# A change to a kernel

A Trainium2 kernel in raw Bass. Each change is traced through the code before it is run; then its result is given, and at the end why.

## The inputs

From the reference program:

~~~python
kernel_name = 'mk_flamingo_gated_d1_seqx_r4_231fa4'
~~~

The reference program's inputs, by name, type and shape:

~~~text
x: float32 [8, 512, 256]
ctx_1024: float32 [8, 512, 256]
g_xattn: float32 [1]
g_ffn: float32 [1]
L0_xattn_Wq: float32 [256, 256]
L0_xattn_Wkv: float32 [256, 512]
L0_xattn_Wout: float32 [256, 256]
L0_xattn_bout: float32 [256]
L0_ffn_w_red: float32 [256, 16]
L0_ffn_wg: float32 [8, 16]
L0_ffn_w1: float32 [8, 256, 1024]
L0_ffn_b1: float32 [8, 1024]
L0_ffn_w2: float32 [8, 1024, 256]
L0_ffn_b2: float32 [8, 256]
~~~

## The kernel

This version passes the check below. Parts that the changes do not touch are left out, as marked.

~~~python
from contextlib import ExitStack
import concourse.bass as bass
from concourse import mybir
F32 = mybir.dt.float32
BF16 = mybir.dt.bfloat16
I32 = mybir.dt.int32
U32 = mybir.dt.uint32
ALU = mybir.AluOpType
ACT = mybir.ActivationFunctionType
AX = mybir.AxisListType
P = 128
B, T, D = 8, 512, 256
TM = 512
KEYS = TM + T
HEADS, DH = 16, 16
QUADS = 4
HQ = HEADS // QUADS
CH = 8
PK = 16 * 2 * HQ
NB = T // P
KB = KEYS // P
KC = D // P
HALVES = 2
COLS = T + KEYS
# ... lines 25 to 31 left out
E, FF, GD = 8, 1024, 16
FC = FF // P
TOK = B * T
WIDE = KC * 2 * FF
# ... lines 36 to 40 left out
FIRST_TABLE = 18
TILES = 39
U = 4
NOTOK = 1 << 20
# ... lines 45 to 50 stand in the diff
        self.sem, self.base, self.n = sem, base, 0
    def add(self, ins, k=1):
        ins.then_inc(self.sem, k)
        self.n += k
        return ins
    def wait(self, eng):
        eng.wait_ge(self.sem, self.base + self.n)
class Ring:
    def __init__(self, depth, before, names):
        self.depth, self.before = depth, before
# ... lines 61 to 65 left out
    def bank(self, kind, *name):
        return self.at[kind][name] % self.depth
    def count(self, b, kind, *name):
        return self.start(b, kind[0]) + self.at[kind][name] + 1
# ... lines 70 to 76 left out
def peel(count, body):
    for p in range(count):
        body(p)
def wait(eng, sem, value):
    if not isinstance(value, int) or value > 0:
        eng.wait_ge(sem, value)
# ... lines 83 to 85 left out
def row_products(pe, c, ar, ps, q, h, i):
    nk = TM + (i + 1) * P
    mine = ar.qs[q][0:SROWS, h, i * P:(i + 1) * P]
    pe.matmul(ps[:, 0:TM], mine, ar.ks[q][0:SROWS, h, 0:TM], start=True, stop=True)
    pe.matmul(ps[:, TM:nk], mine, ar.ks[q][0:SROWS, h, TM:nk], start=True, stop=False)
    return pe.matmul(ps[:, nk - P:nk], c["identb"][:], c["mask_q"][:], start=False, stop=True)
def row_maximum(dve, c, ps, q, h, i):
    return dve.tensor_reduce(c[f"nm{q % 2}"][:, i, h:h + 1], ps[:, 0:TM + (i + 1) * P], AX.X, ALU.max, negate=True)
class Arena:
    def __init__(self, s, nc, c):
        NQ, NK, NV = HQ * T, HQ * KEYS, KB * HQ * 32 * 2
# ... lines 97 to 119 left out
def project(nc, c, ar, x, ctx, wq, wkv, parts_d, v_d, before):
    with ExitStack() as s:
        def sb(name, shape, dt):
            return s.enter_context(nc.sbuf_tensor(name, shape, dt))
        def sem(name):
            return s.enter_context(nc.semaphore(name))
# ... lines 126 to 142 left out
        w_in = sem("w_in")
        x_in = [sem(f"x_in{p}") for p in range(2)]
        stat_done, mean_done, var_done, rstd_done, norm_done = (
            sem(n) for n in ("stat_done", "mean_done", "var_done", "rstd_done", "norm_done"))
        tr_done, tr_out = sem("tr_done"), sem("tr_out")
        qk_done, first_out, rest_out, second_out, third_out = (
            sem(n) for n in ("qk_done", "first_out", "rest_out", "second_out", "third_out"))
        v_done, v_out = sem("v_done"), sem("v_out")
        ones_set = sem("ones_set")
        passed_pool, passed_dve = sem("passed_pool1"), sem("passed_dve1")
        part_st, v_st = ar.part_st, ar.v_st
        early_done, early_read = sem("early_done"), sem("early_read")
# ... lines 155 to 170 left out
        def load(sp, b, p):
# ... lines 172 to 181 left out
        with nc.Block() as block:
# ... lines 183 to 276 left out
            def _(act):
                def columns(b, p, t):
                    act.wait_ge(tr_done, 4 * b + t + 1)
                    half, k = t // 2, t % 2
                    act.activation(xcT[p][:, k, half * 512:(half + 1) * 512], psT[t % 2], ACT.Copy).then_inc(tr_out, 1)
# ... lines 282 to 288 left out
                def second(i, p, u):
                    b, hf, k = 2 * i + p, u // 3, ORDER[u % 3]
                    act.wait_ge(rest_out, UN * b + u + 1)
                    act.activation(part[p][hf][:, 1, k * 512:(k + 1) * 512], rest[u % 2][:], ACT.Copy).then_inc(second_out, 1)
# ... lines 293 to 318 left out
            def _(pe):
                def columns(i, p, t):
# ... lines 321 to 325 left out
                    wait(pe, tr_out, 4 * b + t - 1)
# ... lines 327 to 330 left out
                def body(i, p, last):
                    b = 2 * i + p
                    after = (i + p, 1 - p)
                    pe.wait_ge(tr_out, 4 * b + 2)
                    for u in range(UN):
                        hf, k = u // 3, ORDER[u % 3]
                        if u == 1:
                            pe.wait_ge(tr_out, 4 * b + 4)
                        wait(pe, rest_out, UN * b + u - 2)
                        for kc in range(KC):
                            w = wq_s[:, kc, hf * P:(hf + 1) * P] if k == 0 else wkv_s[:, kc, hf * P:(hf + 1) * P]
                            cols = slice(TM, KEYS) if k == 0 else slice((k - 1) * 512, k * 512)
                            ins = pe.matmul(psQ[u % 3], w, xcT[p][:, kc, cols], start=kc == 0, stop=kc == KC - 1)
# ... lines 344 to 350 left out
                    for t in range(4):
                        wait(pe, v_out, 4 * b + t - 1)
                        for n in range(2):
                            for kc in range(KC):
                                ins = pe.matmul(psV[t % 2][:, n, :], xcT[p][:, kc, (2 * t + n) * P:(2 * t + n + 1) * P],
                                                wkv_s[:, kc, D:2 * D], start=kc == 0, stop=kc == KC - 1)
# ... lines 357 to 371 left out
class Tail:
    def __init__(self, s, nc):
        def sb(name, shape, dt):
            return s.enter_context(nc.sbuf_tensor(name, shape, dt))
        def sem(name):
            return s.enter_context(nc.semaphore(name))
        self.raw = [sb(f"raw{p}", [P, T], F32) for p in range(2)]
        self.pk = [sb(f"pk{k}", [P, T], F32) for k in range(KC)]
        self.ot = [sb(f"ot{k}", [P, T], F32) for k in range(KC)]
        self.lc = sb("lc", [P, T // CH], F32)
        self.li = sb("li", [P, T // CH], F32)
        self.xres = sb("xres", [P, NB, D], F32)
        self.row = sb("row", [P, NB, ROW], F32)
        self.st = sb("st2", [P, NB, 6], F32)
        self.mv = sb("mv2", [P, NB, 2], F32)
# ... lines 387 to 393 stand in the diff
        self.ex = sb("ex", [P, NB, E], F32)
        self.esum = sb("esum", [P, NB], F32)
        self.einv = sb("einv", [P, NB], F32)
# ... lines 397 to 400 left out
        self.cumr = sb("cumr", [P, NB, E], F32)
# ... lines 402 to 416 left out
        self.tr = sb("tr", [1, FULL], F32)
        self.tr2 = sb("tr2", [1, FULL], F32)
        self.pk_in = [sem(f"pk_in{p}") for p in range(2)]
        (self.o_out, self.l_inv, self.r_in, self.ot_done, self.xb_done, self.l_in, self.l_st, self.x_in, self.chain, self.ve_done,
         self.rstd_done, self.ex_done, self.hn_done, self.idx_ready, self.row_out, self.step, self.pad_set, self.pad_ready,
         self.pad_out, self.dummy_out, self.table_done, self.passed_pool, self.passed_dve) = (
            sem(n) for n in ("o_out", "l_inv", "r_in", "ot_done", "xb_done", "l_in", "l_st", "xres_in", "chain", "ve_done",
                             "rstd2_done", "ex_done", "hn2_done", "idx_ready", "row_out", "step2", "pad_set", "pad_ready",
                             "pad_out", "dummy_out", "table_done", "passed_pool4", "passed_dve4"))
class Pieces:
    def __init__(self, bank, done, read, count, reused):
        self.bank, self.done, self.read, self.count, self.reused = bank, done, read, count, reused
# ... lines 429 to 441 left out
def spread(sp, tl, inv_d, tb, k):
    sp.wait_ge(tl.l_st, 16 * (tb + 1))
    for h in range(P // DH):
        o = P // DH * k + h
        sp.dma_start(tl.hT[DH * h:DH * (h + 1), k, :], inv_d[o:o + 1, :].to_broadcast([DH, T])).then_inc(tl.r_in, 16)
# ... lines 447 to 452 left out
def divide(pool, c, tl, tb):
    pool.wait_ge(tl.x_in, 16 * (tb + 1))
    pool.tensor_tensor(tl.xres[:], tl.xres[:], c["boutb"][:].unsqueeze(1).to_broadcast([P, NB, D]), ALU.add).then_inc(tl.xb_done, 1)
    pool.wait_ge(tl.r_in, 16 * (P // DH) * KC * (tb + 1))
    for k in range(KC):
        pool.tensor_tensor(tl.ot[k][:], tl.pk[k][:], tl.hT[:, k, :], ALU.mult).then_inc(tl.ot_done, 1)
def scatter(pool, tl, rows_d, tb):
    pool.wait_ge(tl.idx_ready, tb + 1)
    pool.sem_inc(tl.passed_pool, 1)
    for n in range(NB):
        pool.indirect_dma_start(rows_d[:, :], bass.IndirectOffsetOnAxis(ap=tl.slots[n][:, 0:1], axis=0),
                                tl.row[:, n, :], None).then_inc(tl.row_out, 16)
# ... lines 465 to 467 left out
def tail_vector(dve, c, tl, tb, p):
    k = Count(tl.chain, N_T * tb)
    row, lg, lmax, cand, cmin, oh = tl.row, tl.lg, tl.lmax, tl.cand, tl.cmin, tl.oh
    bc = lambda a: a.unsqueeze(2).to_broadcast([P, NB, E])
    bank = lambda j: p.bank(j)[:, 0:NB * E].rearrange("p (n e) -> p n e", e=E)
# ... lines 473 to 487 stand in the diff
    def mean():
        k.wait(dve)
        dve.sem_inc(tl.passed_dve, 1)
# ... lines 491 to 494 left out
    def scalars():
        dve.wait_ge(tl.rstd_done, tb + 1)
        k.wait(dve)
        dve.tensor_copy(row[:, :, D:D + 1], tl.rs[:].unsqueeze(2))
# ... lines 499 to 507 stand in the diff
        k.add(dve.tensor_tensor(tl.dif[:], lg[:], bc(lmax[:]), ALU.subtract))
        assert k.n == C_DIF
        k.add(dve.tensor_tensor(tl.eq[:], lg[:], bc(lmax[:]), ALU.is_equal))
    def candidates():
        k.wait(dve)
        k.add(dve.scalar_tensor_tensor(cand[:], tl.eq[:], -float(E), c["eiota"][:], ALU.mult, ALU.add))
    def least():
        k.wait(dve)
        k.add(dve.tensor_reduce(cmin[:], cand[:], AX.X, ALU.min))
    def one_hot():
# ... lines 518 to 520 left out
    def total():
        dve.wait_ge(tl.ex_done, tb + 1)
        k.add(dve.tensor_reduce(tl.esum[:], tl.ex[:], AX.X, ALU.add))
    def inverse():
        k.wait(dve)
        k.add(dve.reciprocal(tl.einv[:], tl.esum[:]))
    def score():
# ... lines 528 to 538 stand in the diff
        k.add(dve.tensor_reduce(tl.slot[:], tl.pick[:], AX.X, ALU.add))
    def slot_ints():
        k.wait(dve)
        for n in range(NB):
            ins = dve.tensor_copy(tl.slots[n][:], tl.slot[:, n:n + 1])
# ... lines 544 to 570 stand in the diff
        pe.matmul(ps[:, 0:NB * E], c["before"][:], o, start=True, stop=False, skip_group_check=True)
        for m in range(1, NB):
            pe.matmul(ps[:, m * E:NB * E], c["onesb"][:], o[:, 0:(NB - m) * E], start=False, stop=False,
                      skip_group_check=True)
        for m in range(NB):
            ins = pe.matmul(ps[:, NB * E:NB * E + E], c["onesb"][:], o[:, m * E:(m + 1) * E], start=False,
                            stop=m == NB - 1, skip_group_check=True)
# ... lines 578 to 587 stand in the diff
    for n in (2 * half, 2 * half + 1):
        ins = act.activation(tl.xres[:, n, :], tl.row[:, n, 0:D], ACT.Identity, bias=tl.row[:, n, D + 1:D + 2],
                             scale=tl.row[:, n, D:D + 1])
    ins.then_inc(tl.hn_done, 1)
# ... lines 592 to 594 left out
def tile_table(dve, c, tl, k, second):
    n, lo = (TILES - FULL, FULL) if second else (FULL, 0)
    ge, gs = (a[:, 0:n * E].rearrange("p (t e) -> p t e", e=E) for a in (tl.ge, tl.gs))
    te, tr, tr2, tf = tl.te[:, 0:n], tl.tr[:, 0:n], tl.tr2[:, 0:n], c["tf"][:, 0:n]
    took, over = tl.took[:, 0:E], tl.took[:, 1:E + 1]
    def whole():
        k.add(dve.tensor_tensor(tl.cf[:], c["run"][0:1, :], c["base"][0:1, :], ALU.subtract))
# ... lines 602 to 631 left out
    def reached():
        k.wait(dve)
        k.add(dve.tensor_tensor(ge, tf.unsqueeze(2).to_broadcast([1, n, E]),
                                tl.end[:].unsqueeze(1).to_broadcast([1, n, E]), ALU.is_ge))
        k.wait(dve)
        k.add(dve.tensor_reduce(te, ge, AX.X, ALU.add))
        k.add(dve.tensor_tensor(gs, ge, tl.skip[:].unsqueeze(1).to_broadcast([1, n, E]), ALU.mult))
# ... lines 639 to 656 left out
class Feed:
    def __init__(self, s, nc, c, rows_d, w1s_d):
# ... lines 659 to 661 left out
        self.row = [c["W1"][:, lo + 2 * ROW * r:lo + 2 * ROW * (r + 1)].bitcast(F32) for r in range(U)]
        self.row_in = [s.enter_context(nc.semaphore(f"row_in{r}")) for r in range(U)]
        self.own_in = [s.enter_context(nc.semaphore(f"own_in{p}")) for p in range(2)]
    def load_row(self, sp, t, r):
        first_row = sp.value_load(self.c["tile_r"][0:1, bass.ds(t, 1)], min_val=0, max_val=DUMMY)
        sp.dma_start(self.row[r], self.rows_d[bass.ds(first_row, P), :]).then_inc(self.row_in[r], 16)
# ... lines 668 to 671 left out
def attend(nc, c, ar, tl, feed, x, w1, b1, w2, parts_d, v_d, w1s_d, sums_d, inv_d, rows_d):
    N_M = 2
    PRO = 6 * HQ - EARLY
    with ExitStack() as s:
        def sb(name, shape, dt):
            return s.enter_context(nc.sbuf_tensor(name, shape, dt))
        def sem(name):
            return s.enter_context(nc.semaphore(name))
        qs, ks, vq, stk_in, v_in = ar.qs, ar.ks, ar.vq, ar.stk_in, ar.v_in
        pr = [c[f"wide{p}"][:].rearrange("p (h n) -> p h n", h=HQ) for p in range(2)]
        raw, xres = tl.raw, tl.xres
        stage = [sb(f"stage{p}", [P, FF], F32) for p in range(2)]
        w1p = [c["W2"][:, ((E - 1) * KC + k) * 2 * FF:((E - 1) * KC + k + 1) * 2 * FF].rearrange("p (s n) -> p s n", s=2)
               for k in range(KC)]
        nm = [c[f"nm{p}"] for p in range(2)]
        mp = sb("mp", [P, NB, 2, HQ], BF16)
        mT = [sb(f"mT{p}", [MROWS, T], BF16) for p in range(2)]
        b1n = raw[1][0:E * FC, 0:P]
        psA = [s.enter_context(nc.psum_tensor(f"psA{p}", [P, KEYS], F32)) for p in range(2)]
        psS = [s.enter_context(nc.psum_tensor(f"psS{p}", [P, 512], F32)) for p in range(3)]
        psO = s.enter_context(nc.psum_tensor("psO", [P, 512], F32))
        stage_in = [sem(f"stage_in{p}") for p in range(2)]
        w_hi, w_lo = sem("w_hi"), sem("w_lo")
        w1_st = [sem(f"w1_st{k}") for k in range(KC)]
        bias_in = sem("bias_in")
        row_done, row_read = sem("row_done"), sem("row_read")
        col_done, col_read = sem("col_done"), sem("col_read")
        pv_done, cleared = sem("pv_done"), sem("cleared")
        shift_made, shift_in = sem("shift_made"), sem("shift_in")
        passed_sp, passed_pool, passed_dve = sem("passed_sp2"), sem("passed_pool2"), sem("passed_dve2")
# ... lines 702 to 707 left out
        def width(bank):
            kb, q0, at = bank[-1]
            return at + T - q0
        def ahead(q, u, last):
            d = 1 if u < 8 else 2
            if last and q + d >= QUADS:
# ... lines 714 to 721 stand in the diff
                if ahead(q, u, last):
                    yield "max", q, u
                if not first and (q, u) in TAIL_ROW:
                    yield "tail", TAIL_ROW[q, u]
        def col_names(first, last):
            for q, u in STEPS:
# ... lines 728 to 731 left out
                if not first and (q, u) in TAIL_COL:
                    yield "tail", TAIL_COL[q, u]
        rows_r = Ring(2, PRO, row_names)
# ... lines 735 to 744 stand in the diff
            body(0, True, False)
            with eng.Fori(1, B - 1) as b:
                body(b, False, False)
            body(B - 1, False, True)
        with nc.Block() as block:
            @block.sync
            def _(sp):
                def load_x(b):
                    sp.dma_start(xres[:], x[bass.ds(b, 1)].rearrange("a (n p) d -> p (a n) d", p=P)).then_inc(tl.x_in, 16)
                def send_shift(q, read):
                    sp.wait_ge(col_read, read)
                    src = mT[q % 2]
                    sp.dma_start(qs[q][SROWS:SROWS + MROWS, :, :],
                                 src[:].unsqueeze(1).to_broadcast([MROWS, HQ, T])).then_inc(shift_in, 16)
# ... lines 759 to 776 left out
                def body(b, first, last):
                    kind = (first, last)
                    for q in range(QUADS):
                        n = b * QUADS + q
                        bn, qn = (b, q + 3) if q == 0 else (b + 1, q - 1)
                        if q == 0 or not last:
                            wait(sp, col_done, cols_r.start(b, first) if q == 0 else cols_r.count(b, kind, "exp", q - 1, 15, 0))
# ... lines 784 to 786 left out
                        if q == 1 and not first:
                            sp.wait_ge(tl.ot_done, KC * b)
                        if not (first and q == 0):
                            repack(sp, tl, sums_d, n - 1, (q - 1) % QUADS)
                        if q == 0 and not first:
# ... lines 792 to 798 stand in the diff
                            store_w1(b, q - 1)
                        if not (last and q == QUADS - 1):
                            send_shift((q + 1) % QUADS, cols_r.count(b, kind, "shift", q))
                        if q == 0 and not first:
                            store_inverses(sp, tl, inv_d, b - 1)
                            for k in range(KC):
# ... lines 805 to 807 left out
                for k in range(KC):
# ... lines 809 to 816 left out
            def _(pool):
                def clear(b, kind, q, g):
                    for k, at in enumerate((0, 512) if g == 2 else (0, 2 * P)):
                        diagonal = pr[g % 2][:, :, at:at + P]
                        pool.wait_ge(col_read, cols_r.count(b, kind, "exp", q, 4 * g + 3, k if g == 2 else 0))
# ... lines 822 to 839 left out
                def body(b, first, last):
                    kind = (first, last)
                    for q in range(QUADS):
# ... lines 843 to 845 left out
                        elif q in (1, 2):
# ... lines 847 to 863 left out
            def _(dve):
                def maxima(filled, ps, q, h, i):
                    dve.wait_ge(row_done, filled)
                    row_maximum(dve, c, ps, q, h, i).then_inc(row_read, 1)
                def shift(q, n, read, taken):
                    dve.wait_ge(row_read, read)
                    wait(dve, col_done, taken)
# ... lines 871 to 875 left out
                dve.wait_ge(tl.pad_set, 1)
                dve.memset(tl.pad[:, D + 3:D + 4].bitcast(I32), NOTOK).then_inc(tl.pad_set, 1)
                for w in range(PRO):
# ... lines 879 to 886 stand in the diff
                    assert first or len(parts) == len(TAIL_DVE)
                    for q in range(QUADS):
                        for u in range(16):
                            if u == 8 and not (last and q == QUADS - 1):
                                if q > 0:
                                    taken = cols_r.count(b, kind, "shift", q - 1)
                                else:
                                    taken = 1 if first else cols_r.count(b - 1, (False, False), "shift", QUADS - 1)
                                shift(q + 1, b * QUADS + q + 1, rows_r.count(b, kind, "max", q, 7), taken)
                            a = ahead(q, u, last)
                            if a:
                                maxima(rows_r.count(b, kind, "max", q, u), psA[rows_r.bank(kind, "max", q, u)], q + a[0], a[1], a[2])
                            if (q, u) == (0, 12) and not first:
                                inverse_sums(dve, tl, b - 1)
                            if not first:
                                for part, place in zip(parts, TAIL_DVE):
# ... lines 903 to 909 stand in the diff
            @block.scalar
            def _(act):
                act.wait_ge(col_done, 1)
                act.activation(mT[0][:], psS[0][0:MROWS, :], ACT.Copy).then_inc(col_read, 1)
                act.wait_ge(col_done, 2)
                act.activation(c["b1T"][:], psS[1][:, 0:E * FC], ACT.Copy).then_inc(col_read, 1)
                def body(b, first, last):
                    kind = (first, last)
                    for q in range(QUADS):
                        n = b * QUADS + q
                        for g in range(4):
                            for h in range(HQ):
# ... lines 922 to 924 left out
                                for k, bank in enumerate(banks(g)):
                                    act.wait_ge(col_done, cols_r.count(b, kind, "exp", q, u, k))
                                    act.activation(pr[g % 2][:, h, 512 * k:512 * k + width(bank)],
                                                   psS[cols_r.bank(kind, "exp", q, u, k)][:, 0:width(bank)], ACT.Exp).then_inc(col_read, 1)
                                if u == 2 and not (first and q == 0):
# ... lines 930 to 932 left out
                                    act.activation(raw[(q - 1) % 2][:], psO[:], ACT.Copy).then_inc(tl.o_out, 1)
                                if u == SHIFT_AT and not (last and q == QUADS - 1):
                                    qq = (q + 1) % QUADS
                                    act.wait_ge(col_done, cols_r.count(b, kind, "shift", q))
                                    wait(act, shift_in, 16 * n)
                                    act.activation(mT[qq % 2][:], psS[cols_r.bank(kind, "shift", q)][0:MROWS, :], ACT.Copy).then_inc(col_read, 1)
                                if not first:
                                    if (q, u) in ((2, 6), (2, 7)):
                                        normal(act, tl, b - 1, u - 6)
                                    if (q, u) in TAIL_COL:
                                        tail_copy(act, tl, pieces(b, kind), TAIL_COL[q, u])
# ... lines 944 to 948 left out
                act.activation(raw[1][:], psO[:], ACT.Copy).then_inc(tl.o_out, 1)
            @block.tensor
            def _(pe):
                def row_scores(ps, reused, q, h, i):
                    wait(pe, row_read, reused)
                    row_products(pe, c, ar, ps, q, h, i).then_inc(row_done, 1)
                def shift_rows(n, ps, reused):
                    pe.wait_ge(shift_made, N_M * (n + 1))
                    wait(pe, col_read, reused)
                    for i in range(NB):
                        ins = pe.matmul(ps[0:MROWS, i * P:(i + 1) * P], mp[:, i].rearrange("p a h -> p (a h)"), c["identb"][:],
                                        start=True, stop=True)
                    ins.then_inc(col_done, 1)
                def key_scores(b, kind, q, u, k):
                    wait(pe, col_read, cols_r.reused(b, kind, "exp", q, u, k))
                    ps, h = psS[cols_r.bank(kind, "exp", q, u, k)], u % HQ
# ... lines 965 to 968 left out
                    ins.then_inc(col_done, 1)
                def values(n, exped, q, g, parts=(0, 1)):
                    pe.wait_ge(col_read, exped)
# ... lines 972 to 980 left out
                for w in range(PRO):
# ... lines 982 to 984 left out
                    row_scores(psA[w % 2], w - 1, q, h, i)
                    if EARLY + w == 19:
                        shift_rows(0, psS[0], 0)
                pe.wait_ge(bias_in, 16)
                pe.transpose(psS[1][:, 0:E * FC], b1n, c["ident"][0:E * FC, 0:E * FC]).then_inc(col_done, 1)
                def body(b, first, last):
                    kind = (first, last)
                    for q in range(QUADS):
                        n = b * QUADS + q
                        pe.wait_ge(shift_in, 16 * (n + 1))
                        for g in range(4):
                            for h in range(HQ):
# ... lines 997 to 1000 left out
                                if a:
# ... lines 1002 to 1005 left out
                                    row_scores(psA[rows_r.bank(kind, "max", q, u)], rows_r.reused(b, kind, "max", q, u), aq, ah, i)
                                if not first and (q, u) in TAIL_ROW:
                                    tail_tensor(pe, c, tl, b - 1, pieces(b, kind), TAIL_ROW[q, u])
                                if h == 1:
                                    if g == 0 and not (first and q == 0):
                                        if q > 0:
                                            exped = cols_r.count(b, kind, "exp", q - 1, 15, 0)
                                        else:
                                            exped = cols_r.start(b, False)
# ... lines 1015 to 1018 left out
                                if g > 0 and h in (1, 3):
                                    values(n, cols_r.count(b, kind, "exp", q, 4 * g - 1, 1), q, g - 1, (h // 2,))
                                if u == SHIFT_AT and not (last and q == QUADS - 1):
                                    shift_rows(n + 1, psS[cols_r.bank(kind, "shift", q)], cols_r.reused(b, kind, "shift", q))
                                if not first and (q, u) in TAIL_COL:
                                    tail_tensor(pe, c, tl, b - 1, pieces(b, kind), TAIL_COL[q, u])
                iterate(pe, body)
                values(B * QUADS - 1, cols_r.count(B - 1, END, "exp", QUADS - 1, 15, 0), QUADS - 1, 3)
def setup(nc, c, g_x, g_f, wout, bout, w_red, wg, first_loads, fill):
    with ExitStack() as s:
        def sb(name, shape, dt):
            return s.enter_context(nc.sbuf_tensor(name, shape, dt))
# ... lines 1031 to 1036 stand in the diff
        wn2 = sb("wn2", [E, 1], F32)
        wn3 = sb("wn3", [E, 1], F32)
        wgn = sb("wgn", [E, GD], F32)
        ints = sb("ints", [P, 64], I32)
        ints_t = sb("ints_t", [1, TILES], I32)
# ... lines 1042 to 1047 stand in the diff
            @block.sync
            def _(sp):
# ... lines 1050 to 1056 stand in the diff
                sp.wait_ge(wload, 32)
                sp.wait_ge(load, 64)
            @block.gpsimd
            def _(pool):
                pool.memset(c["ident"][:], 0.0).then_inc(built, 1)
                pool.memset(c["identb"][:], 0.0).then_inc(built, 1)
                pool.memset(c["mask_q"][:], 0.0).then_inc(built, 1)
                pool.memset(c["before"][:], 1.0).then_inc(built, 1)
                pool.memset(c["onesb"][:], 1.0)
                pool.memset(c["mhalf"][:], -0.5).then_inc(built, 1)
                pool.wait_ge(built, 5)
                for m in (c["ident"], c["identb"]):
                    pool.affine_select(out=m[:], in_=m[:], compare_op=ALU.not_equal, fill=1.0, base=0,
                                       pattern=[[-1, P]], channel_multiplier=1).then_inc(built, 1)
# ... lines 1071 to 1089 left out
            def _(dve):
# ... lines 1091 to 1094 left out
                dve.tensor_copy(c["run"][:], ints[:, 32:40])
                dve.tensor_copy(c["base"][:], ints[:, 32:40])
                dve.tensor_copy(c["tokf"][:], ints[:, 40:40 + NB])
                dve.wait_ge(load, 64)
# ... lines 1099 to 1106 left out
                dve.tensor_scalar(wgn[:], wg_s[:], wn[:, 0:1], None, ALU.mult).then_inc(scaled, 1)
                dve.wait_ge(tanh_done, 1)
                dve.tensor_copy(c["tgf"][:], tg[:, 1:2])
                dve.wait_ge(wload, 32)
                dve.tensor_scalar(c["boutb"][:], c["boutb"][:], tg[:, 0:1], None, ALU.mult)
# ... lines 1112 to 1137 stand in the diff
        def sem(name):
            return s.enter_context(nc.semaphore(name))
        W2, b1T = c["W2"], c["b1T"]
        own, row, row_in, own_in = feed.own, feed.row, feed.row_in, feed.own_in
# ... lines 1142 to 1145 left out
        hh = [sb(f"hh{p}", [P, KC, 2, P], BF16) for p in range(2)]
# ... lines 1147 to 1151 left out
        psE = s.enter_context(nc.psum_tensor("fE", [P, 512], F32))
        psH = [s.enter_context(nc.psum_tensor(f"fH{p}", [P, 4, P], F32)) for p in range(4)]
        psY = [s.enter_context(nc.psum_tensor(f"fY{p}", [P, 512], F32)) for p in range(2)]
        stored = [sem(f"stored{r}") for r in range(U)]
        bias_in = sem("b2_in")
        end_done, end_read = sem("end_done"), sem("end_read")
        (hn_done, tr_done, hi_out, lo_out, h_done, g_done, ghi_done, glo_done, y_done, y_sum, res_done, passed_pool) = (
            sem(n) for n in ("hn_done", "tr_done", "hi_out", "lo_out", "h_done", "g_done", "ghi_done", "glo_done",
                             "y_done", "y_sum", "res_done", "passed_pool3"))
        passed_sp = sem("passed_sp3")
        pieces = Pieces(lambda j: psE, lambda j: end_done, lambda j: end_read, lambda j: j + 1, lambda j: j)
# ... lines 1163 to 1177 left out
        with nc.Block() as block:
            @block.sync
            def _(sp):
# ... lines 1181 to 1190 left out
                def body(i, r):
# ... lines 1192 to 1201 left out
                    if isinstance(i, int):
                        if t == 2:
                            collect(sp, tl, sums_d, LAST)
                        if t == 3:
# ... lines 1206 to 1212 stand in the diff
                tiles(sp, body)
            @block.gpsimd
            def _(pool):
                def body(i, r):
# ... lines 1217 to 1220 left out
                    if isinstance(i, int):
                        t = U * i + r
                        if t == 2:
# ... lines 1224 to 1230 stand in the diff
                    pool.wait_ge(stored[r], 16 * ((TILES + U - 1 - r) // U))
            @block.scalar
            def _(act):
                def high(i, r):
                    act.wait_ge(tr_done, U * i + r + 1)
                    act.activation(hh[r % 2][:, :, 0, :], psT[:, 0:D].rearrange("p (k n) -> p k n", k=KC),
                                   ACT.Copy).then_inc(hi_out, 1)
# ... lines 1238 to 1242 left out
                                             bias=b1T[:, bass.ds(e * FC + f, 1)])
                    ins.then_inc(g_done, 1)
                def body(i, r):
# ... lines 1246 to 1254 stand in the diff
                    gelu(e, i, r, 0)
                    after = ahead(i, r, 1)
                    if after:
                        high(*after)
                    gelu(e, i, r, 1)
                    if isinstance(i, int):
                        if t == 10:
# ... lines 1262 to 1269 stand in the diff
            @block.vector
            def _(dve):
                def norm(i, r):
                    dve.wait_ge(row_in[r], 16 * (i + 1))
                    dve.tensor_scalar(hn[r % 2][:], row[r][:, 0:D], row[r][:, D:D + 1], row[r][:, D + 1:D + 2],
                                      ALU.mult, ALU.add).then_inc(hn_done, 1)
                def low(i, r):
                    dve.wait_ge(hi_out, U * i + r + 1)
                    dve.tensor_tensor(hh[r % 2][:, :, 1, :], psT[:, 0:D].rearrange("p (k n) -> p k n", k=KC),
# ... lines 1279 to 1286 left out
                def result(i, r):
# ... lines 1288 to 1296 left out
                    dve.wait_ge(y_sum, t + 1)
                    wait(dve, stored[r], 16 * i)
                    dve.tensor_copy(ids[r][:], row[r][:, D + 3:D + 4].bitcast(U32))
# ... lines 1300 to 1306 stand in the diff
                def body(i, r):
                    for k in at(VECTOR_START, i, r):
                        parts[k]()
# ... lines 1310 to 1314 left out
                    for k in at(VECTOR_MID, i, r):
# ... lines 1316 to 1321 left out
                    elif not isinstance(i, int) or i > 0:
                        result(i - 1, U - 1)
                    for k in at(VECTOR_END, i, r):
                        parts[k]()
                    if isinstance(i, int):
# ... lines 1327 to 1333 stand in the diff
                norm(0, 0)
                norm(0, 1)
                low(0, 0)
# ... lines 1337 to 1339 left out
            def _(pe):
                def rows_T(i, r):
                    pe.wait_ge(hn_done, U * i + r + 1)
                    for k in range(KC):
                        ins = pe.transpose(psT[:, k * P:(k + 1) * P], hn[r % 2][:, k * P:(k + 1) * P], c["ident"][:])
                    ins.then_inc(tr_done, 1)
                def hidden(r, j):
                    p = r % 2
                    for k in range(4):
                        f, n = 4 * j + k, 0
                        for kc in range(KC):
                            for a, b in ((0, 0), (0, 1), (1, 0)):
                                n += 1
                                ins = pe.matmul(psH[2 * p + j][:, k, :], own[p][:, kc, a, f * P:(f + 1) * P],
                                                hh[p][:, kc, b, :], start=n == 1, stop=n == 3 * KC)
# ... lines 1355 to 1365 left out
                def body(i, r):
# ... lines 1367 to 1373 left out
                    if isinstance(i, int) and t in PIECE_MID:
                        tail_tensor(pe, c, tl, LAST, pieces, PIECE_MID[t])
# ... lines 1376 to 1385 left out
                    if isinstance(i, int) and t in PIECE_END:
                        tail_tensor(pe, c, tl, LAST, pieces, PIECE_END[t])
# ... lines 1388 to 1391 left out
def build(nc, x, ctx_1024, g_xattn, g_ffn, wq, wkv, wout, bout, w_red, wg, w1, b1, w2, b2, out):
    parts_d = nc.dram_tensor("qk_parts", (B, HALVES, 3, P, COLS), BF16, kind="Internal").ap()
    v_d = nc.dram_tensor("v_quads", (B, P, QUADS * KB * HQ * 32), F32, kind="Internal").ap()
    w1s_d = nc.dram_tensor("w1_split", (E, P, KC, 2, FF), BF16, kind="Internal").ap()
    sums_d = nc.dram_tensor("sums", (HEADS, T), F32, kind="Internal").ap()
    inv_d = nc.dram_tensor("inv_sums", (HEADS, T), F32, kind="Internal").ap()
    rows_d = nc.dram_tensor("sorted_rows", (DUMMY + P, ROW), F32, kind="Internal").ap()
    with ExitStack() as s:
        c = {}
        for name, shape, dt in (("ident", [P, P], F32), ("identb", [P, P], BF16), ("mask_q", [P, P], BF16),
# ... lines 1402 to 1408 stand in the diff
        ar = Arena(s, nc, c)
        for p in range(2):
            c[f"nm{p}"] = s.enter_context(nc.sbuf_tensor(f"nm{p}", [P, NB, HQ], F32))
        c["sel"] = s.enter_context(nc.sbuf_tensor("sel", [P, HQ], BF16))
        project(nc, c, ar, x, ctx_1024, wq, wkv, parts_d, v_d,
                lambda first_loads, fill: setup(nc, c, g_xattn, g_ffn, wout, bout, w_red, wg, first_loads, fill))
# ... lines 1415 to 1417 left out
        tl = Tail(s, nc)
# ... lines 1419 to 1423 left out
def kernel(**inputs):
# ... lines 1425 to 1434 left out
    out = nc.dram_tensor("out_0_dram", (B, T, D), _mybir.dt.float32, kind="ExternalOutput").ap()
# ... lines 1436 to 1438 left out
~~~

## The check

Each version is built for the chip and then run in the instruction-level simulator with its race detector on. The run must end, and the outputs must be finite and agree with the reference within bounds. A version can fail by a data race, a semaphore race, a deadlock, NaN or inf, wrong values, a read of memory that it has not written, or a refusal by the build. The simulator fills memory that was never written with NaN and refuses most reads of bytes that still belong to an earlier tile.

## Change 1, to the kernel above

~~~diff
--- before.py
+++ after.py
@@ -45,6 +45,7 @@
 QUAD = HQ * T + HQ * KEYS + KB * HQ * 32 * 2
 N_T = 17
 C_MEAN, C_SCAL, C_DIF, C_OH = 4, 5, 7, 11
+X_PIECES, T_PIECES, LOGITS, RANKS = (0, 1, 2), (3, 4), 5, 6
 MASKED = -1e30
 class Count:
     def __init__(self, sem, base=0):
@@ -387,7 +388,6 @@
         self.ve = sb("ve2", [P, NB], F32)
         self.rs = sb("rs2", [P, NB], F32)
         self.hT = sb("hT", [P, KC, T], F32)
-        self.redT = sb("redT", [GD, T], F32)
         self.lg = sb("lg", [P, NB, E], F32)
         self.lmax = sb("lmax", [P, NB], F32)
         self.dif = sb("dif", [P, NB, E], F32)
@@ -473,15 +473,17 @@
     def x1(n):
         if n == 0:
             dve.wait_ge(tl.xb_done, tb + 1)
+        m = 2 if n == 2 else 1
         dve.wait_ge(p.done(n), p.count(n))
-        dve.tensor_tensor(row[:, n, 0:D], p.bank(n)[:, 0:D], tl.xres[:, n, :], ALU.add).then_inc(p.read(n), 1)
+        dve.tensor_tensor(row[:, n:n + m, 0:D], p.bank(n)[:, 0:m * D].rearrange("p (n d) -> p n d", d=D), tl.xres[:, n:n + m, :],
+                          ALU.add).then_inc(p.read(n), 1)
     def token():
-        dve.wait_ge(p.read(3), p.count(3))
+        dve.wait_ge(p.read(2), p.count(2))
         k.add(dve.tensor_copy(row[:, :, D + 3:D + 4].bitcast(I32), c["tokf"][:].unsqueeze(2)))
         k.wait(dve)
         k.add(dve.tensor_scalar(c["tokf"][:], c["tokf"][:], float(T), None, ALU.add))
     def stats(n):
-        dve.wait_ge(p.read(n), p.count(n))
+        dve.wait_ge(p.read(min(n, 2)), p.count(min(n, 2)))
         ins = dve.bn_stats(tl.st[:, n, :], row[:, n, 0:D])
         if n == NB - 1:
             k.add(ins)
@@ -499,9 +501,7 @@
         k.add(dve.scalar_tensor_tensor(row[:, :, D + 1:D + 2], tl.mv[:, :, 0:1], -1.0, tl.rs[:].unsqueeze(2), ALU.mult, ALU.mult))
         assert k.n == C_SCAL
     def logits():
-        dve.wait_ge(p.done(7), p.count(7))
-        dve.tensor_copy(lg[:], bank(7)).then_inc(p.read(7), 1)
-        dve.wait_ge(p.read(7), p.count(7))
+        dve.wait_ge(p.read(LOGITS), p.count(LOGITS))
         k.add(dve.tensor_reduce(lmax[:], lg[:], AX.X, ALU.max))
     def differ():
         k.wait(dve)
@@ -528,11 +528,11 @@
         k.wait(dve)
         k.add(dve.tensor_scalar(row[:, :, D + 2:D + 3], tl.einv[:].unsqueeze(2), c["tgf"][:, 0:1], None, ALU.mult))
     def ranks():
-        dve.wait_ge(p.done(8), p.count(8))
+        dve.wait_ge(p.done(RANKS), p.count(RANKS))
         run = c["run"]
-        k.add(dve.tensor_tensor(tl.cumr[:], bank(8), run[:].unsqueeze(1).to_broadcast([P, NB, E]), ALU.add))
-        k.wait(dve)
-        dve.tensor_tensor(run[:], run[:], p.bank(8)[:, NB * E:NB * E + E], ALU.add).then_inc(p.read(8), 1)
+        k.add(dve.tensor_tensor(tl.cumr[:], bank(RANKS), run[:].unsqueeze(1).to_broadcast([P, NB, E]), ALU.add))
+        k.wait(dve)
+        dve.tensor_tensor(run[:], run[:], p.bank(RANKS)[:, NB * E:NB * E + E], ALU.add).then_inc(p.read(RANKS), 1)
         k.add(dve.tensor_tensor(tl.pick[:], tl.cumr[:], oh[:], ALU.mult))
     def slot_sum():
         k.wait(dve)
@@ -544,27 +544,27 @@
         ins.then_inc(tl.idx_ready, 1)
         assert k.n == N_T, k.n
     return [lambda: x1(0), lambda: stats(0), lambda: x1(1), lambda: stats(1), lambda: x1(2), lambda: stats(2),
-            lambda: x1(3), token, lambda: stats(3), mean, scalars, logits, differ, candidates, least, one_hot, total, inverse,
+            token, lambda: stats(3), mean, scalars, logits, differ, candidates, least, one_hot, total, inverse,
             score, ranks, slot_sum, slot_ints]
 def tail_tensor(pe, c, tl, tb, p, j):
     wait(pe, p.read(j), p.reused(j))
     ps = p.bank(j)
-    if j < 4:
+    if j in X_PIECES:
         pe.wait_ge(tl.ot_done, KC * tb + KC)
-        for k in range(KC):
-            ins = pe.matmul(ps[:, 0:D], tl.ot[k][:, j * P:(j + 1) * P], c["wout"][:, k, :], start=k == 0, stop=k == KC - 1)
-    elif j < 6:
+        for m in range(2 if j == 2 else 1):
+            for k in range(KC):
+                ins = pe.matmul(ps[:, m * D:(m + 1) * D], tl.ot[k][:, (j + m) * P:(j + m + 1) * P], c["wout"][:, k, :],
+                                start=k == 0, stop=k == KC - 1)
+    elif j in T_PIECES:
         pe.wait_ge(tl.hn_done, 2 * tb + 2)
+        k = j - T_PIECES[0]
         for n in range(NB):
-            ins = pe.transpose(ps[:, n * P:(n + 1) * P], tl.xres[:, n, (j - 4) * P:(j - 3) * P], c["ident"][:])
-    elif j == 6:
-        pe.wait_ge(p.read(5), p.count(5))
-        for k in range(KC):
-            ins = pe.matmul(ps[0:GD, :], c["wred"][:, k, :], tl.hT[:, k, :], start=k == 0, stop=k == KC - 1)
-    elif j == 7:
-        pe.wait_ge(p.read(6), p.count(6))
+            ins = pe.transpose(ps[:, n * P:(n + 1) * P], tl.xres[:, n, k * P:(k + 1) * P], c["ident"][:])
+    elif j == LOGITS:
+        pe.wait_ge(p.read(T_PIECES[1]), p.count(T_PIECES[1]))
         for n in range(NB):
-            ins = pe.matmul(ps[:, n * E:(n + 1) * E], tl.redT[:, n * P:(n + 1) * P], c["wgT"][:], start=True, stop=True)
+            for k in range(KC):
+                ins = pe.matmul(ps[:, n * E:(n + 1) * E], tl.hT[:, k, n * P:(n + 1) * P], c["wrg"][:, k, :], start=k == 0, stop=k == KC - 1)
     else:
         pe.wait_ge(tl.chain, N_T * tb + C_OH)
         o = tl.oh[:].rearrange("p n e -> p (n e)")
@@ -578,10 +578,10 @@
     ins.then_inc(p.done(j), 1)
 def tail_copy(act, tl, p, j):
     act.wait_ge(p.done(j), p.count(j))
-    if j < 6:
-        ins = act.activation(tl.hT[:, j - 4, :], p.bank(j)[:], ACT.Copy)
+    if j in T_PIECES:
+        ins = act.activation(tl.hT[:, j - T_PIECES[0], :], p.bank(j)[:], ACT.Copy)
     else:
-        ins = act.activation(tl.redT[:], p.bank(j)[0:GD, :], ACT.Copy)
+        ins = act.activation(tl.lg[:].rearrange("p n e -> p (n e)"), p.bank(j)[:, 0:NB * E], ACT.Copy)
     ins.then_inc(p.read(j), 1)
 def normal(act, tl, tb, half):
     act.wait_ge(tl.chain, N_T * tb + C_SCAL)
@@ -714,8 +714,8 @@
                 return None
             return d, (2 + u // 4) % HQ, u % 4
         SHIFT_AT = 11
-        TAIL_ROW = {(1, 10): 0, (1, 12): 1, (1, 14): 2, (2, 0): 3, (2, 14): 7, (3, 2): 8}
-        TAIL_COL = {(2, 8): 4, (2, 10): 5, (2, 12): 6}
+        TAIL_ROW = {(1, 10): 0, (1, 12): 1, (1, 14): 2, (3, 2): RANKS}
+        TAIL_COL = {(2, 8): T_PIECES[0], (2, 10): T_PIECES[1], (2, 12): LOGITS}
         STEPS = [(q, u) for q in range(QUADS) for u in range(16)]
         def row_names(first, last):
             for q, u in STEPS:
@@ -735,10 +735,11 @@
         cols_r = Ring(3, 2, col_names)
         END = (False, True)
         def pieces(b, kind):
-            ring = lambda j: cols_r if j in (4, 5, 6) else rows_r
-            return Pieces(lambda j: (psS if j in (4, 5, 6) else psA)[ring(j).bank(kind, "tail", j)],
-                          lambda j: col_done if j in (4, 5, 6) else row_done,
-                          lambda j: col_read if j in (4, 5, 6) else row_read,
+            in_cols = T_PIECES + (LOGITS,)
+            ring = lambda j: cols_r if j in in_cols else rows_r
+            return Pieces(lambda j: (psS if j in in_cols else psA)[ring(j).bank(kind, "tail", j)],
+                          lambda j: col_done if j in in_cols else row_done,
+                          lambda j: col_read if j in in_cols else row_read,
                           lambda j: ring(j).count(b, kind, "tail", j),
                           lambda j: ring(j).reused(b, kind, "tail", j))
         def iterate(eng, body):
@@ -792,7 +793,7 @@
                             collect(sp, tl, sums_d, b - 1)
                         if q == 3:
                             if not first:
-                                sp.wait_ge(col_done, cols_r.count(b, kind, "tail", 5))
+                                sp.wait_ge(col_done, cols_r.count(b, kind, "tail", T_PIECES[1]))
                             load_x(b)
                         load_weights(b, q)
                         if q in (1, 2):
@@ -879,8 +880,8 @@
                     maxima(w + 1, psA[w % 2], *place(EARLY + w))
                     if EARLY + w == 15:
                         shift(0, 0, w + 1, 0)
-                TAIL_DVE = ((1, 10), (1, 11), (1, 12), (1, 13), (1, 14), (1, 15), (2, 0), (2, 1), (2, 1), (2, 2), (2, 5), (2, 14),
-                            (2, 15), (2, 15), (3, 0), (3, 0), (3, 1), (3, 1), (3, 2), (3, 2), (3, 3), (3, 4))
+                TAIL_DVE = ((1, 10), (1, 11), (1, 12), (1, 13), (1, 14), (1, 15), (2, 1), (2, 1), (2, 2), (2, 5), (2, 13),
+                            (2, 14), (2, 14), (2, 15), (2, 15), (3, 1), (3, 1), (3, 2), (3, 2), (3, 3), (3, 4))
                 def body(b, first, last):
                     kind = (first, last)
                     parts = None if first else tail_vector(dve, c, tl, b - 1, pieces(b, kind))
@@ -903,7 +904,7 @@
                                     if place == (q, u):
                                         part()
                             if last and (q, u) == (3, 5):
-                                dve.wait_ge(row_read, rows_r.count(b, kind, "tail", 8))
+                                dve.wait_ge(row_read, rows_r.count(b, kind, "tail", RANKS))
                                 for part in tile_table(dve, c, tl, Count(tl.step), False):
                                     part()
                 iterate(dve, body)
@@ -1031,6 +1032,9 @@
         def sem(name):
             return s.enter_context(nc.semaphore(name))
         gates = sb("gates", [P, 2], F32)
+        wred = sb("wred", [P, KC, GD], F32)
+        wredT = sb("wredT", [GD, D], F32)
+        wgT = sb("wgT", [GD, E], F32)
         wg_s = sb("wg_s", [E, GD], F32)
         wsq = sb("wsq", [E, GD], F32)
         wn = sb("wn", [E, 1], F32)
@@ -1042,6 +1046,7 @@
         tg = sb("tg", [P, 2], F32)
         ps = s.enter_context(nc.psum_tensor("ps_setup", [P, 512], F32))
         sel_set = sem("sel_set")
+        tr_out = sem("wg_tr_out")
         load, wload, built, ints_set, tanh_done, step, norm_done, scaled, tr = (
             sem(n) for n in ("g_load", "w_load", "built", "ints_set", "tanh_done", "step", "wg_norm", "scaled", "wg_tr"))
         with nc.Block() as block:
@@ -1050,7 +1055,7 @@
                 sp.dma_start(gates[:, 0:1], g_x.rearrange("(a n) -> a n", a=1).to_broadcast([P, 1])).then_inc(load, 16)
                 sp.dma_start(gates[:, 1:2], g_f.rearrange("(a n) -> a n", a=1).to_broadcast([P, 1])).then_inc(load, 16)
                 sp.dma_start(wg_s[:], wg).then_inc(load, 16)
-                sp.dma_start(c["wred"][:], w_red.rearrange("(k p) n -> p k n", p=P)).then_inc(load, 16)
+                sp.dma_start(wred[:], w_red.rearrange("(k p) n -> p k n", p=P)).then_inc(load, 16)
                 sp.dma_start(c["wout"][:], wout.rearrange("(k p) n -> p k n", p=P)).then_inc(wload, 16)
                 sp.dma_start(c["boutb"][:], bout.rearrange("(a n) -> a n", a=1).to_broadcast([P, D])).then_inc(wload, 16)
                 first_loads(sp)
@@ -1112,26 +1117,38 @@
                 dve.tensor_scalar(c["wout"][:].rearrange("p q n -> p (q n)"), c["wout"][:].rearrange("p q n -> p (q n)"),
                                   tg[:, 0:1], None, ALU.mult)
                 dve.wait_ge(tr, 1)
-                dve.tensor_copy(c["wgT"][:], ps[0:GD, 0:E])
+                dve.tensor_copy(wredT[:], ps[0:GD, 0:D]).then_inc(tr_out, 1)
+                dve.wait_ge(tr, 2)
+                dve.tensor_copy(wgT[:], ps[0:GD, D:D + E]).then_inc(tr_out, 1)
+                dve.wait_ge(tr, 3)
+                dve.tensor_copy(c["wrg"][:].rearrange("p k e -> p (k e)"), ps[:, 0:KC * E])
             @block.scalar
             def _(act):
                 act.wait_ge(load, 64)
                 act.activation(tg[:], gates[:], ACT.Tanh).then_inc(tanh_done, 1)
             @block.tensor
             def _(pe):
+                pe.wait_ge(load, 64)
+                pe.wait_ge(built, 7)
+                for k in range(KC):
+                    ins = pe.transpose(ps[0:GD, k * P:(k + 1) * P], wred[:, k, :], c["ident"][:])
+                ins.then_inc(tr, 1)
                 pe.wait_ge(scaled, 1)
-                pe.wait_ge(built, 7)
-                pe.transpose(ps[0:GD, 0:E], wgn[:], c["ident"][0:E, 0:E]).then_inc(tr, 1)
+                pe.transpose(ps[0:GD, D:D + E], wgn[:], c["ident"][0:E, 0:E]).then_inc(tr, 1)
+                pe.wait_ge(tr_out, 2)
+                for k in range(KC):
+                    ins = pe.matmul(ps[:, k * E:(k + 1) * E], wredT[:, k * P:(k + 1) * P], wgT[:], start=True, stop=True)
+                ins.then_inc(tr, 1)
 def experts(nc, c, tl, feed, b2, sums_d, inv_d, rows_d, out):
     out_d = out.rearrange("b t d -> (b t) d")
     LAST = B - 1
     SPREAD_AT = {4: 0, 5: 1}
-    PIECE_MID = {6: 0, 7: 2, 11: 4, 13: 7, 14: 8}
-    PIECE_END = {6: 1, 7: 3, 11: 5, 12: 6}
-    VECTOR_START = {7: (2,), 8: (6,)}
-    VECTOR_MID = {6: (0,), 7: (4,), 8: (7, 8), 13: (11, 12, 13), 14: (16, 17, 18, 19)}
-    VECTOR_END = {6: (1,), 7: (3, 5), 8: (9,), 9: (10,), 13: (14, 15), 14: (20, 21)}
-    TABLE_AT = {15: (0, 1), 16: (2, 3)}
+    PIECE_MID = {6: 0, 7: 2, 11: T_PIECES[0], 12: LOGITS, 13: RANKS}
+    PIECE_END = {6: 1, 11: T_PIECES[1]}
+    VECTOR_START = {7: (2,)}
+    VECTOR_MID = {6: (0,), 7: (4,), 8: (7,), 12: (10, 11, 12), 13: (15, 16, 17, 18)}
+    VECTOR_END = {6: (1,), 7: (3, 5, 6), 8: (8,), 9: (9,), 12: (13, 14), 13: (19, 20)}
+    TABLE_AT = {14: (0, 1), 15: (2, 3)}
     with ExitStack() as s:
         def sb(name, shape, dt):
             return s.enter_context(nc.sbuf_tensor(name, shape, dt))
@@ -1206,7 +1223,7 @@
                             store_inverses(sp, tl, inv_d, LAST)
                         if t in SPREAD_AT:
                             spread(sp, tl, inv_d, LAST, SPREAD_AT[t])
-                        if t == 17:
+                        if t == 16:
                             send_pads()
                 sp.dma_start(b2b, b2.rearrange("(a e) d -> a (e d)", a=1).to_broadcast([P, E * D])).then_inc(bias_in, 16)
                 repack(sp, tl, sums_d, B * QUADS - 1, QUADS - 1)
@@ -1224,7 +1241,7 @@
                             divide(pool, c, tl, LAST)
                         if t == 7:
                             rstd(pool, c, tl, LAST)
-                        if t == 13:
+                        if t == 12:
                             scatter(pool, tl, rows_d, LAST)
                 tiles(pool, body)
                 for r in range(U):
@@ -1246,9 +1263,7 @@
                     t = U * i + r
                     if isinstance(i, int):
                         if t == 12:
-                            tail_copy(act, tl, pieces, 5)
-                        if t == 13:
-                            tail_copy(act, tl, pieces, 6)
+                            tail_copy(act, tl, pieces, T_PIECES[1])
                         if t == FULL:
                             act.wait_ge(tl.table_done, 6)
                     e = expert_of(act, t)
@@ -1262,8 +1277,9 @@
                             normal(act, tl, LAST, 0)
                             normal(act, tl, LAST, 1)
                         if t == 11:
-                            tail_copy(act, tl, pieces, 4)
-                        if t == 13:
+                            tail_copy(act, tl, pieces, T_PIECES[0])
+                        if t == 12:
+                            tail_copy(act, tl, pieces, LOGITS)
                             gates(act, tl, LAST)
                 high(0, 0)
                 tiles(act, body)
@@ -1300,7 +1316,7 @@
                     dve.scalar_tensor_tensor(res[r], y[:], row[r][:, D + 2:D + 3], row[r][:, 0:D],
                                              ALU.mult, ALU.add).then_inc(res_done, 1)
                 def pad_rows():
-                    dve.wait_ge(end_read, 9)
+                    dve.wait_ge(end_read, RANKS + 1)
                     dve.tensor_copy(tl.padi[:], c["run"][0:1, :]).then_inc(tl.pad_ready, 1)
                 parts = tail_vector(dve, c, tl, LAST, pieces)
                 table = tile_table(dve, c, tl, Count(tl.step, FIRST_TABLE), True)
@@ -1327,7 +1343,7 @@
                         t = U * i + r
                         if t == 1:
                             inverse_sums(dve, tl, LAST)
-                        if t == 14:
+                        if t == 13:
                             pad_rows()
                     for k in at(TABLE_AT, i, r):
                         table[k]()
@@ -1402,7 +1418,7 @@
                                 ("before", [P, P], BF16), ("onesb", [P, P], BF16),
                                 ("mhalf", [P, NB], F32), ("half", [P, 1], F32), ("eiota", [P, NB, E], F32),
                                 ("run", [P, E], F32), ("base", [P, E], F32), ("tokf", [P, NB], F32),
-                                ("wred", [P, KC, GD], F32), ("wout", [P, KC, D], F32), ("boutb", [P, D], F32), ("wgT", [GD, E], F32),
+                                ("wrg", [P, KC, E], F32), ("wout", [P, KC, D], F32), ("boutb", [P, D], F32),
                                 ("tgf", [P, 1], F32), ("tf", [1, TILES], F32), ("b1T", [P, E * FC], F32), ("tile_e", [1, TILES], I32), ("tile_w", [1, TILES], I32), ("tile_r", [1, TILES], I32)):
             c[name] = s.enter_context(nc.sbuf_tensor(name, shape, dt))
         c["W1"] = s.enter_context(nc.sbuf_tensor("W1", [P, E * KC * 2 * FF], BF16))
~~~

### Trace

1. The hunks in order.
- Constants: X_PIECES (0,1,2), T_PIECES (3,4), LOGITS 5, RANKS 6.
- Tail: `redT` is removed.
- `tail_vector`: `x1(2)` covers blocks 2 and 3 with 512 columns. `token` and `stats` wait on piece 2. `logits` waits on an ACT copy into `lg`. Ranks become piece 6. The list loses one entry.
- `tail_tensor`: pieces are renumbered, the reduction piece is gone, and logits are `hT` times `wrg`.
- `tail_copy`: ACT now writes `lg`.
- attend: TAIL_ROW, TAIL_COL, `pieces`, the `load_x` wait, TAIL_DVE and the table wait.
- setup: local `wred`, `wredT`, `wgT`, and semaphore `wg_tr_out`; two transposes and a product share the one bank `ps`.
- experts: schedules move earlier by one tile. build: `wrg` [P,KC,E] replaces `wred` and `wgT`.

2. Does the parts list match its places? The parts are x1(0), stats0, x1(1), stats1, x1(2), stats2, token, stats3, mean, scalars, logits, differ, candidates, least, one_hot, total, inverse, score, ranks, slot_sum, slot_ints, which makes 21. TAIL_DVE has 6 places at (1,10) to (1,15), then 2+1+1 up to (2,5), 1 at (2,13), 2+2 at (2,14) and (2,15), 2+2 at (3,1) and (3,2), and 1+1. That is also 21. x1(2) is entry 4 at (1,14), where TAIL_ROW puts piece 2. Ranks is entry 18 at (3,2), where TAIL_ROW puts RANKS. Ring order holds, since a max precedes a tail at each step in both places.

3. Do the chain counts hold? Token gives 2 and stats3 gives 3; mean ends at 4 and scalars at 5. Logits is 6, differ 7 = C_DIF, equality 8, candidates 9, minimum 10, one-hot 11 = C_OH. The number of counted instructions in `logits` is still one, and its removed copy was not counted. `assert k.n == N_T` is therefore still met.

4. Is the doubled x1 legal? For n = 2, m = 2: `row[:, 2:4, 0:D]`, `bank[:, 0:512]` viewed [P,2,256], and `xres[:, 2:4, :]`. There is one PSUM input, and 512 fp32 are exactly one bank. The PE writes columns 0:256 with a complete two-step group, then 256:512 with its own start. The second start clears bits, not data, and the first group is already closed, so the sums stand. `stats(3)` maps through `min(n, 2)` to the same read count.

5. Logits arithmetic: `hT[:, k, n*P:(n+1)*P]` is [128,128] and `wrg[:, k, :]` is [128,8], accumulated over k in 8 columns. Each n closes its group before the next start. This equals (h·wred)·wg. The removed wait on piece 6's read guarded `redT`, which no longer exists; the needed wait for `hT` is `pe.wait_ge(p.read(T_PIECES[1]), ...)`, and ACT increments after copy 4, which follows copy 3.

6. Who orders ACT's write of `lg` against DVE's reads from the previous batch? ACT runs `normal` earlier in the batch, and that waits for `chain >= N_T * tb + C_SCAL`. With tb = 1 this is 22, above the first batch's 17, so its max, subtract and is_equal reads are complete. DVE reads the new `lg` behind `dve.wait_ge(p.read(LOGITS), ...)`. Closed both ways.

7. Could attend stall? DVE at (2,13) waits for ACT's copy at (2,12), which waits for PE's piece at (2,12). PE there waits for the ACT copy at (2,10). By then DVE has executed its maxima through (2,13), so none of those needs a later DVE step. No cycle.

8. Experts: end_done order is pieces 0 and 1 at tile 6, 2 at 7, 3 and 4 at 11, 5 at 12, 6 at 13. Vector entries visit 0 to 20 once each; entry 4 precedes 3, which is harmless. DVE at the middle of tile 12 waits for end_read 6, given by ACT after its second gelu of tile 12. Whether that gelu needs DVE work after its middle point lies in omitted lines; the printed prologue runs `norm` two ahead, so `high` of tile 13 is not blocked. `pad_rows` waits for 7, the ranks' increment from tile 13. Pool's scatter, the table and the pads each move one tile with their producers.

9. Setup operands: `wred` is loaded by the fourth DMA on `load`, and PE waits for 64. `ident` is ready at built 7. Transposes give [16,128] twice into columns 0:256 and [16,8] into 256:264. The product is [16,128] transposed times [16,8] into columns 0:16. `wredT` and `wgT` are both written before `tr_out` reaches 2, and the final product waits for 2, so overwriting columns 0:16 comes after the first copy. SBUF growth is about 1.2 KB per partition at setup.

10. Is every other access to `ps` ordered? All of it is one 2 KiB bank, and every 16-partition access is in quadrant 0. DVE does `dve.wait_ge(tr, 1)` then `dve.tensor_copy(wredT[:], ps[0:GD, 0:D])`. PE, after raising tr to 1, does `pe.wait_ge(scaled, 1)` and then `pe.transpose(ps[0:GD, D:D + E], ...)`. `scaled` is raised by the `wgn` instruction, which stands before that copy in DVE's stream. It therefore does not say that the copy is finished. The copy asks for tr 1, not 2, so it does not follow the second transpose either. The only wait of PE on this copy is `pe.wait_ge(tr_out, 2)`, placed after the second transpose.

11. Do disjoint columns save it? The Trainium skill's PSUM page says that a TensorE write and a VectorE read in one bank and quadrant collide even at disjoint columns, and that PSUM must be guarded by bank and quadrant, not address. If `scaled` arrives early, DVE's wait for `wload` probably pushes the copy later, but that is timing, not an order. The replaced code had a single transpose and a single read behind it, so this pair is new.

12. Weighing: the tail renumbering, counts, groups and `lg` reuse close on their waits. The unordered pair in setup, PE's second transpose into `ps` against DVE's copy of `wredT` out of it, remains open and comes early in the run. The forecast is a PSUM bank conflict reported as a data race; the doubt is whether the detector counts disjoint columns of one bank, since the values themselves would be right.

Verdict before the run: it fails with a data race (chance of passing: 40 in 100).

### Result

The version failed with a data race.

~~~text
PsumBankConflict: PSUM bank conflict (core 0): PE WRITE(ps_setup) and the earlier DVE READ(ps_setup) both use PSUM bank 7, partitions 0-31, and nothing orders them: the earlier instruction is DVE instruction #15 and engine PE is only synchronized with DVE instructions through #11.
Prior Instruction I-127 : DVE TensorCopy wait:S[wg_tr]>=1 out=[dt.float32@wredT_set:[[256, 16], [1, 256]]] in=[dt.float32@ps_setup_set:[[512, 16], [1, 256]]]  update:S[wg_tr_out]++1
Current Instruction I-143 :  PE Matmult wait:S[scaled]>=1 out=[dt.float32@ps_setup_set+256:[[512, 16], [1, 8]]] in=[dt.float32@ident_set:[[128, 8], [1, 8]], dt.float32@wgn_set:[[16, 8], [1, 16]]] start_tensor_calc=True stop_tensor_calc=True is_transpose=True tile_size=(32, 32) tile_position=(0, 0)  update:S[wg_tr]++1
~~~

## Trying a fix

Step 10 found this fault: I-143 is the transpose of `wgn` into `ps_setup_set+256`, I-127 the `wredT` copy, DVE #15. PE's wait on `scaled` covers DVE only through #11. The repair places a wait for that copy's `tr_out` increment before the second transpose.

~~~diff
--- before.py
+++ after.py
@@ -1135,4 +1135,5 @@
                 ins.then_inc(tr, 1)
                 pe.wait_ge(scaled, 1)
+                pe.wait_ge(tr_out, 1)
                 pe.transpose(ps[0:GD, D:D + E], wgn[:], c["ident"][0:E, 0:E]).then_inc(tr, 1)
                 pe.wait_ge(tr_out, 2)
~~~

PE and DVE now alternate on bank 7: `tr` 1, `tr_out` 1, `tr` 2, `tr_out` 2, `tr` 3. The first copy waits only for `tr` 1 and loads, so the new wait closes no cycle. No count or space changes, and the increment to 2 follows the wait for 1. The remaining risk is a second fault later in the renumbered tail, whose schedules rest partly on left-out lines; the traced waits there look sound. Chance of passing: 86 in 100.

The patched version passed the check.

The run confirms that `pe.wait_ge(tr_out, 1)` orders the pair and that no second fault lay behind it in the check; the patched version was not run on a chip. The patch cures the fault. It gives up the overlap of the `wgn` transpose with the first copy, which one bank and quadrant does not allow. The forecast's "waits only for `tr` 1 and loads" is false: `dve.wait_ge(tanh_done, 1)` also stands before that copy. The ACT instruction that raises `tanh_done` waits only for `load`, so that wait closes no cycle either.

## Why change 1 failed

Two engines that use PSUM must be ordered by bank and quadrant, not by address; the Trainium skill's PSUM page states this. By that page an overlap on a chip raises `PSUM_COLLISION` and mostly corrupts the read. Before the change, `setup` had one transpose into `ps` and one DVE read behind `dve.wait_ge(tr, 1)`, so no later PE write could meet that read.

The trace in hindsight. The forecast of the trace was right, and steps 10 and 11 decided it. The result settles the doubt in step 12: the checker counts disjoint columns of one bank. Step 12's "the values themselves would be right" is false for a chip: the PSUM page says that colliding readers mostly get wrong data. Step 1's "`token` and `stats` wait on piece 2" is too wide: `stats(0)` and `stats(1)` wait on pieces 0 and 1, through `min(n, 2)`. Step 1's "two transposes and a product" counts groups of work: the code issues three transposes and two matmuls into `ps`. Its "schedules move earlier by one tile" is too wide as well: pieces 0 to 2 and the two transpose pieces keep tiles 6, 7 and 11, while the logits, the ranks and what follows them move. Step 9's "about 1.2 KB" is the size of the new tiles: `wrg` takes 64 bytes where the old `wred` and `wgT` took 160, so the net growth at setup is 1088 bytes. Step 8 leaves a question about ACT's second gelu to omitted lines; the patched version passed with that schedule unchanged. The recounts hold: 21 parts and 21 places, chain 5, 7, 11 and 17, `end_read` 7, and 1184 bytes of new setup tiles.

To carry over. When a change adds an access to a PSUM bank and quadrant that another engine also uses, check that waits order each such pair one way or the other, directly or through a third engine, since disjoint columns of one bank and quadrant still conflict. Where the later access is TensorE's, a wait on an increment made by the earlier VectorE read, or by a later VectorE compute instruction, gives that order; an increment made before the read does not.
